# A change to a kernel

A Trainium2 kernel in raw Bass. Each change is traced through the code before it is run; then its result is given, and at the end why.

## The inputs

From the reference program:

~~~python
kernel_name = 'mk_sandwich_d1_jaxref_r8_d90a60'
_drawn_inputs = setup_inputs
def setup_inputs(seed: int=0):
    np.random.seed(seed)
    _w = jnp.asarray
    def _L0_attn_setup():
        import jax, jax.numpy as jnp
        import numpy as np
        B, S, D = (2, 256, 128)
        H, P = (16, 64)
        NUM_OUT = 128
        key = jax.random.key(seed)
        ks = jax.random.split(key, 9)
        sc = 0.05
        return {'x': jax.random.normal(ks[0], (B, S, D), jnp.float32), 'q_w': jax.random.normal(ks[1], (H, P, D), jnp.float32) * sc, 'q_b': jax.random.normal(ks[2], (H, 1, P), jnp.float32) * sc, 'k_w': jax.random.normal(ks[3], (H, P, D), jnp.float32) * sc, 'k_b': jax.random.normal(ks[4], (H, 1, P), jnp.float32) * sc, 'v_w': jax.random.normal(ks[5], (H, P, D), jnp.float32) * sc, 'v_b': jax.random.normal(ks[6], (H, 1, P), jnp.float32) * sc, 'l_w': jax.random.normal(ks[7], (NUM_OUT, P * H), jnp.float32) * sc, 'l_b': jax.random.normal(ks[8], (1, NUM_OUT), jnp.float32) * sc}
    _L0_attn_in = _L0_attn_setup()
    def _L0_ffn_setup():
        import jax, jax.numpy as jnp
        import numpy as np
        B, S, D, FF, E, L = (8, 256, 128, 512, 16, 4)
        def _unipool_layer(xt, router, W1, W2):
            logits = xt @ router
            probs = jax.nn.softmax(logits, axis=-1)
            w = jnp.max(probs, axis=-1)
            idx = jnp.argmax(probs, axis=-1)
            def body(acc, params):
                w1, w2, i = params
                h = jax.nn.silu(xt @ w1) @ w2
                sel = jnp.where(idx == i, w, 0.0)
                return (acc + sel[:, None] * h, None)
            out, _ = jax.lax.scan(body, jnp.zeros_like(xt), (W1, W2, jnp.arange(W1.shape[0])))
            return out
        key = jax.random.key(seed)
        k0, k1, k2, k3 = jax.random.split(key, 4)
        x = jax.random.normal(k0, (B, S, D), dtype=jnp.float32)
        routers = jax.random.normal(k1, (L, D, E), dtype=jnp.float32) * 0.02
        W1 = jax.random.normal(k2, (E, D, FF), dtype=jnp.float32) * 0.02
        W2 = jax.random.normal(k3, (E, FF, D), dtype=jnp.float32) * 0.02
        return {'x': x, 'routers': routers, 'W1': W1, 'W2': W2}
    _L0_ffn_in = _L0_ffn_setup()
    _d = {'L0_attn_x': _L0_attn_in['x'], 'L0_attn_q_w': _L0_attn_in['q_w'], 'L0_attn_q_b': _L0_attn_in['q_b'], 'L0_attn_k_w': _L0_attn_in['k_w'], 'L0_attn_k_b': _L0_attn_in['k_b'], 'L0_attn_v_w': _L0_attn_in['v_w'], 'L0_attn_v_b': _L0_attn_in['v_b'], 'L0_attn_l_w': _L0_attn_in['l_w'], 'L0_attn_l_b': _L0_attn_in['l_b'], 'L0_ffn_routers': _L0_ffn_in['routers'], 'L0_ffn_W1': _L0_ffn_in['W1'], 'L0_ffn_W2': _L0_ffn_in['W2']}
    _x0 = _d['L0_attn_x']
    _d['L0_attn_x'] = jax.random.normal(jax.random.fold_in(jax.random.key(seed), 1), (4, 512, 128), dtype=_x0.dtype)
    del _x0
    return _d
def setup_inputs(seed=0):
    import zlib
    import numpy as np
    out = dict(_drawn_inputs(seed))
    spreads = {}
    factors = {'L0_attn_q_b': 8.0,
     'L0_attn_k_b': 3.369,
     'L0_ffn_routers': 8.0,
     'L0_ffn_W1': 8.0,
     'L0_ffn_W2': 8.0}
    for name, (base, spread) in spreads.items():
        noise = np.random.default_rng([zlib.crc32(name.encode()), seed]).standard_normal(out[name].shape)
        drawn = base * np.exp(spread * noise) if base else spread * noise
        out[name] = jnp.asarray(drawn.astype(out[name].dtype))
    for name, factor in factors.items():
        out[name] = (out[name] * factor).astype(out[name].dtype)
    return out
~~~

## The kernel

This version passes the check below. Parts that the changes do not touch are left out, as marked.

~~~python
from contextlib import ExitStack
import concourse.bass as bass
from concourse import mybir
F32 = mybir.dt.float32
F16 = mybir.dt.float16
BF16 = mybir.dt.bfloat16
F32R = mybir.dt.float32r
I32 = mybir.dt.int32
ALU = mybir.AluOpType
ACT = mybir.ActivationFunctionType
AX_X = mybir.AxisListType.X
P = 128
LN_EPS = 1e-5
W_SCALE = 64.0
ROUND = 1.5 * 2.0 ** 23
ROW = P + 2
INVALID = 100.0
def sandwich_kernel(nc, x_in, q_w, q_b, k_w, k_b, v_w, v_b, l_w, l_b, routers, W1, W2, out):
    B, S, D = x_in.shape
    H, DH, _ = q_w.shape
    L, _, E = routers.shape
    FF = W1.shape[2]
    NT = B * S // P
    TPB = S // P
    HD = H * DH
    NPAIR = H // 2
    NP = B * NPAIR
    FC = FF // P
    NS = NT + E - 1
    GROUPS = [range(g, min(g + 8, NS)) for g in range(0, NS, 8)]
    NGR = len(GROUPS)
    GROUPS0 = [range(0, NT - TPB), range(NT - TPB, NT)]
    NGR0 = len(GROUPS0)
    HALF = 2048
# ... lines 35 to 37 left out
    rows = nc.dram_tensor("rows", [1 + NS * P, ROW], F32, kind="Internal").ap()
    ffn_out = nc.dram_tensor("ffn_out", [NT * P, ROW], F32, kind="Internal").ap()
    with ExitStack() as ctx:
        def sem(name):
            return ctx.enter_context(nc.semaphore(name))
        def sb(name, shape, dt=F32, of=ctx):
            return of.enter_context(nc.sbuf_tensor(name, shape, dt))
# ... lines 45 to 59 left out
        before = sb("before", [P, P], BF16)
        ones = sb("ones", [P, P], BF16)
        iota_b = sb("iota_b", [P, P], F16)
        iota_a = sb("iota_a", [P, NS])
# ... lines 64 to 69 left out
        wT_lo = sb("wT_lo", [P, 3, HD], F16, att)
        lwT = sb("lwT", [P, NPAIR, D], F32, att)
        brow = sb("brow", [2 * NPAIR, P], F32, att)
        bcol = sb("bcol", [P, 2 * NPAIR], F32, att)
        lb_row = sb("lb_row", [1, D], F32, att)
        lb_parts = sb("lb_parts", [1, 2, D], F32R, att)
        ones_row = sb("ones_row", [1, P], F32R, att)
        vb_all = sb("vb_all", [P, HD], F32, att)
        q_pair = sb("q_pair", [P, 2, 2, S], F16, att)
        k_pair = sb("k_pair", [P, 2, 2, S], F16, att)
        q_stack = sb("q_stack", [P, 2, 2, S], F16, att)
        k_stack = sb("k_stack", [P, 2, 2, 2, S], F16, att)
        v_sb = sb("v_sb", [P, 2, TPB, P], F32, att)
        vp = sb("vp", [P, TPB, P], F32, att)
        e_sb = tok_mem[:, 0:TPB * 2 * S].rearrange("p (t h s) -> p t h s", t=TPB, h=2)
        ctxT = sb("ctxT", [P, NPAIR, B * S], F32, att)
        w_raw = ctxT[:, 0:2, :].rearrange("p a (b j c) -> p (a b) j c", b=2, j=NPAIR)
        mx = sb("mx", [P, TPB, 2], F32, att)
        nmx = sb("nmx", [P, TPB, 2], F32, att)
        minus_sc = sb("minus_sc", [P, 1], F32, att)
        esum = sb("esum", [P, TPB, 2], F32, att)
        rsum = sb("rsum", [P, TPB, 2], F32, att)
        att_n = xn
        att.close()
        hT = sb("hT", [P, 2, FC, P])
        w1_hi = sb("w1_hi", [P, E * FF], F32R)
        w1_lo = sb("w1_lo", [P, E * FF], F32R)
        expert_m = sb("expert_m", [P, NS, E])
        xg = sb("xg", [P, NS, ROW])
        on_b = sb("on_b", [P, NS, P], F16)
        on_a = sb("on_a", [P, NS, NS], F16)
        lg = sb("lg", [P, NS, E])
        rel = sb("rel", [P, NS, E])
        cand = sb("cand", [P, NS, E])
        ex = sb("ex", [P, NS, E])
        chosen = sb("chosen", [P, NS, E], BF16)
        part = sb("part", [P, E])
        earlier = sb("earlier", [P, E], BF16)
        ranked = sb("ranked", [P, NS, E])
        first = sb("first", [P, NS, E])
        under = sb("under", [P, NS, E])
        lmax = sb("lmax", [P, NS])
        zsum = sb("zsum", [P, NS])
        weight = sb("weight", [P, NS])
        expert = sb("expert", [P, NS])
        empty = sb("empty", [P, NS])
        rank = sb("rank", [P, NS])
        tile_in = sb("tile_in", [P, NS])
        pos_a = sb("pos_a", [P, NS])
        pos_b = sb("pos_b", [P, NS])
        tiles_e = sb("tiles_e", [P, E])
        cum_e = sb("cum_e", [P, E])
        first_e = sb("first_e", [P, E])
        eid = sb("eid", [P, NS])
        beyond = sb("beyond", [P, NS])
        w_off = sb("w_off", [P, NS], I32)
        src_i = sb("src_i", [P, NS], I32)
        slot_hi = sb("slot_hi", [P, 2, P], F32R)
        slot_lo = sb("slot_lo", [P, 2, P], F32R)
        th = sb("th", [P, 2, FF])
        act_h = sb("act_h", [P, 2, FF])
        yT = sb("yT", [P, 2, P])
        tok_i = sb("tok_i", [P, NS], I32)
        rowsT = hT[:, :, :, :].rearrange("p u c k -> p u (c k)")
        got = w1_raw[:, 0:NT * ROW].rearrange("p (t d) -> p t d", d=ROW)
        ps = [ctx.enter_context(nc.psum_tensor(f"ps{i}", [P, 512], F32)) for i in range(8)]
        ps_ctx, ps_q, ps_k, ps_v = ps[4:8]
        x_loaded = [sem(f"x_loaded{b}") for b in range(B)]
        b_loaded, w_loaded, vb_loaded, ffn_loaded = sem("b_loaded"), sem("w_loaded"), sem("vb_loaded"), sem("ffn_loaded")
        router_loaded = sem("router_loaded")
        consts = sem("consts")
        ln_stat, ln_var, ln_std, ln_rstd, ln_out = sem("ln_stat"), sem("ln_var"), sem("ln_std"), sem("ln_rstd"), sem("ln_out")
        lb_hi = sem("lb_hi")
        ln_out_s = sem("ln_out_s")
        prep_T, prep_hi, prep_done = sem("prep_T"), sem("prep_hi"), sem("prep_done")
        q_ready, k_ready, v_ready = sem("q_ready"), sem("k_ready"), sem("v_ready")
        q_hi, k_hi, q_lo, k_lo = sem("q_hi"), sem("k_hi"), sem("q_lo"), sem("k_lo")
        v_out = sem("v_out")
        q_stacked, k_stacked = ([[sem(f"{m}_stacked{u}{hd}") for hd in range(2)] for u in range(2)]
                                for m in "qk")
        scores_ready, max_done, nmax_done, exp_done = sem("scores_ready"), sem("max_done"), sem("nmax_done"), sem("exp_done")
        rsum_done, vp_done, ctx_step, ctx_copied = sem("rsum_done"), sem("vp_done"), sem("ctx_step"), sem("ctx_copied")
        proj_ready, shift_ready, att_done, x1_done = sem("proj_ready"), sem("shift_ready"), sem("att_done"), sem("x1_done")
        xn_T, xn_copied, rows_written = sem("xn_T"), sem("xn_copied"), sem("rows_written")
        numbered, filled = sem("numbered"), sem("filled")
        logits0_ready, lg_copied, rel_ready, exp_ready = sem("logits0_ready"), sem("lg_copied"), sem("rel_ready"), sem("exp_ready")
        chosen_ready, ranks_ready, ranks_read = sem("chosen_ready"), sem("ranks_ready"), sem("ranks_read")
        weight_ready, on_a_ready, on_b_ready, inv_ready = sem("weight_ready"), sem("on_a_ready"), sem("on_b_ready"), sem("inv_ready")
        src_ready, w_off_ready = sem("src_ready"), sem("w_off_ready")
        route = sem("route")
        gathered = [sem(f"gathered{t}") for t in range(NS)]
        w1_hi_ready, w1_lo_pool, w1_lo_dve, lo_out = sem("w1_hi_ready"), sem("w1_lo_pool"), sem("w1_lo_dve"), sem("lo_out")
        xT_in, xT_out, h_in, th_done, h_done = sem("xT_in"), sem("xT_out"), sem("h_in"), sem("th_done"), sem("h_done")
        hT_in, hT_out, y_in, y_done = sem("hT_in"), sem("hT_out"), sem("y_in"), sem("y_done")
        yT_in, yT_out, logit_in = sem("yT_in"), sem("yT_out"), sem("logit_in")
        y_written = sem("y_written")
        slot_stat, slot_done = sem("slot_stat"), sem("slot_done")
        scattered = sem("scattered")
        got_loaded = [sem(f"got_loaded{b}") for b in range(B)]
        fin_std, fin_rstd, fin_shift = sem("fin_std"), sem("fin_rstd"), sem("fin_shift")
        fin_norm = [sem("fin_norm_v"), sem("fin_norm_s")]
        fin_ready, stored = sem("fin_ready"), sem("stored")
        block = ctx.enter_context(nc.Block())
        ps_xT, ps_yT, ps_y, ps_rank = ps[0:4]
        ps_h, ps_hT, ps_inv = ps[4:6], ps[6:8], ps[0]
        ROUTE0_STEPS, ROUTE_STEPS = 33, 65
        ROUTE_AT = [[tiles[-1] + 5 + n for n in range(8)] for tiles in GROUPS[:-1]]
        last_group = GROUPS[-2][-1] + 5
        ROUTE_AT[-1] = [last_group + n for n in (0, 0, 1, 1, 2, 3, 4, 5)]
        RANKS_AT = [at[3] for at in ROUTE_AT]
        EXP_AT = [at[0] for at in ROUTE_AT] + [NS + 99]
        ps_out = [ps_q, ps_k, ps_v, ps_ctx]
        ps_lg = [ps[1]] * (B - 1) + [ps[0]]
        EARLY_SPLITS, DVE_SPLITS = 4, 5
        NV = 2
        SC = float(DH) ** -0.5 / (W_SCALE * W_SCALE)
        PREP = [("x", b, 0) for b in range(B)] + [("w", m, g) for m in (1, 0, 2, 3) for g in range(2)]
        NPREP = len(PREP) - 2
        NLN = 3
        @block.sync
        def _(sp):
            for b in range(B):
                sp.dma_start(x_sb[:, b * TPB:(b + 1) * TPB, :], x_rows[:, b * TPB:(b + 1) * TPB, :]).then_inc(x_loaded[b], 16)
            def stack_k(u):
                for hd in range(2):
                    for half in range(2):
                        sp.dma_start(k_stack[64 * half:64 * half + 64, u, hd, :, :],
                                     k_pair[64 * hd:64 * hd + 64, u, :, :]).then_inc(k_stacked[u][hd], 16)
            def stack_q(u):
                for half, hd, hl in ((0, 0, 0), (1, 0, 1), (1, 1, 0), (0, 1, 1)):
                    sp.dma_start(q_stack[64 * half:64 * half + 64, u, hd, :],
                                 q_pair[64 * hd:64 * hd + 64, u, hl, :]).then_inc(q_stacked[u][hd], 16)
            def load_expert(e):
                sp.dma_start(w1_raw[:, bass.ds(e * FF, FF)].unsqueeze(1),
                             W1[bass.ds(e, 1), :, :].rearrange("e d f -> d e f")).then_inc(ffn_loaded, 16)
                sp.dma_start(w2_sb[:, bass.ds(e * FC * D, FC * D)].rearrange("p (c d) -> p c d", c=FC),
                             W2[bass.ds(e, 1), :, :].rearrange("e (c p) d -> p (e c) d", p=P)).then_inc(ffn_loaded, 16)
            for i in range(2):
                sp.wait_ge(k_lo, i + 1)
                stack_k(i)
                sp.wait_ge(q_lo, i + 1)
                stack_q(i)
            load_expert(0)
            with sp.Fori(1, NP // 2) as g:
                scored = [sp.to_reg(16 * g - 8), sp.to_reg(16 * g)]
                written = [sp.to_reg(2 * g + 1), sp.to_reg(2 * g + 2)]
                for u in range(2):
                    sp.wait_ge(scores_ready, scored[u])
                    sp.wait_ge(k_lo, written[u])
                    stack_k(u)
                    sp.wait_ge(q_lo, written[u])
                    stack_q(u)
                load_expert(g)
            sp.wait_ge(ctx_step, 4 * NP)
            for b in range(B):
                sp.dma_start(x_sb[:, b * TPB:(b + 1) * TPB, :], x_rows[:, b * TPB:(b + 1) * TPB, :]).then_inc(x_loaded[b], 16)
            sp.wait_ge(ffn_loaded, 32 * E)
            sp.dma_start(rows[0:1, :], w1_raw[0:1, 0:ROW]).then_inc(rows_written, 16)
            sp.dma_start(rows[1 + NT * P:1 + NS * P, :].rearrange("(t p) d -> p t d", p=P),
                         w1_raw[:, 0:(NS - NT) * ROW].rearrange("p (t d) -> p t d", d=ROW)).then_inc(rows_written, 16)
            sp.wait_ge(numbered, 1)
            sp.wait_ge(weight_ready, NGR0)
            for b in range(B):
                sp.dma_start(rows[1 + b * S:1 + (b + 1) * S, :].rearrange("(t p) d -> p t d", p=P),
                             xn[:, b * TPB:(b + 1) * TPB, :]).then_inc(rows_written, 16)
            with sp.Fori(0, L - 1) as l:
                weighted = [sp.to_reg(NGR * l + g + NGR0 + 1) for g in range(NGR)]
                sp.wait_ge(xT_in, sp.to_reg(NS * l + NS))
                for g, tiles in enumerate(GROUPS):
                    sp.wait_ge(weight_ready, weighted[g])
                    lo, hi = tiles[0], tiles[-1] + 1
                    sp.dma_start(rows[1 + lo * P:1 + hi * P, :].rearrange("(t p) d -> p t d", p=P),
                                 xg[:, lo:hi, :]).then_inc(y_written, 16)
            sp.wait_ge(scattered, 16 * NS)
            for b in range(B):
                sp.dma_start(got[:, b * TPB:(b + 1) * TPB, :],
                             ffn_out[b * S:(b + 1) * S, :].rearrange("(t p) d -> p t d", p=P)).then_inc(got_loaded[b], 16)
            for b in range(B):
                sp.wait_ge(fin_ready, b + 1)
                sp.dma_start(out_rows[:, b * TPB:(b + 1) * TPB, :], got[:, b * TPB:(b + 1) * TPB, 0:D]).then_inc(stored, 16)
            sp.wait_ge(stored, 16 * B)
        @block.gpsimd
        def _(pool):
            nc.gpsimd.memset(ident[:, :], 0.0).then_inc(consts, 1)
            nc.gpsimd.memset(eps[:, :], LN_EPS).then_inc(consts, 1)
            pool.wait_ge(consts, 2)
            nc.gpsimd.affine_select(out=ident[:, :], in_=ident[:, :], compare_op=ALU.not_equal, fill=1.0,
                                    base=0, pattern=[[-1, P]], channel_multiplier=1).then_inc(consts, 1)
            nc.gpsimd.memset(minus_sc[:, :], -SC).then_inc(consts, 1)
            g = dict(allow_small_or_imprecise_dtypes=True)
            nc.gpsimd.iota(iota_b[:, :], [[1, P]], base=0, channel_multiplier=0, **g).then_inc(consts, 1)
            nc.gpsimd.iota(iota_a[:, :], [[1, NS]], base=0, channel_multiplier=0, **g).then_inc(consts, 1)
            low_tiles = HALF // P
            nc.gpsimd.iota(label[:, 0:low_tiles], [[P, low_tiles]], base=1, channel_multiplier=1, **g).then_inc(consts, 1)
            nc.gpsimd.iota(label[:, low_tiles:NS], [[P, NS - low_tiles]], base=1 - HALF, channel_multiplier=1, **g).then_inc(consts, 1)
            nc.gpsimd.memset(one_row[:, :], 1.0).then_inc(consts, 1)
            nc.gpsimd.memset(ones[:, :], 1.0).then_inc(consts, 1)
            nc.gpsimd.memset(before[:, :], 1.0).then_inc(consts, 1)
            pool.wait_ge(consts, 11)
            nc.gpsimd.affine_select(out=before[:, :], in_=before[:, :], compare_op=ALU.is_ge, fill=0.0,
                                    base=-1, pattern=[[1, P]], channel_multiplier=-1).then_inc(consts, 1)
            pool.dma_start(router_sb[:, :].rearrange("p (l e) -> p l e", l=L),
                           routers.rearrange("l d e -> d l e")).then_inc(router_loaded, 16)
            with pool.Fori(0, NP) as i:
                for n in range(2 * TPB):
                    pool.wait_ge(max_done, 8 * i + (n + 1))
                    nc.gpsimd.tensor_tensor(nmx[:, n // 2, n % 2:n % 2 + 1], mx[:, n // 2, n % 2:n % 2 + 1],
                                            minus_sc[:, :], ALU.mult).then_inc(nmax_done, 1)
            pool.wait_ge(ctx_step, 4 * NP)
            nc.gpsimd.iota(xn[:, :, D:ROW], [[P, NT], [0, ROW - D]], base=0, channel_multiplier=1,
                           allow_small_or_imprecise_dtypes=True).then_inc(numbered, 1)
            pool.wait_ge(proj_ready, B)
            nc.gpsimd.iota(expert_m[:, :, :], [[0, NS], [1, E]], base=-E, channel_multiplier=0,
                           allow_small_or_imprecise_dtypes=True).then_inc(filled, 1)
            def gather(t):
                pool.indirect_dma_start(xg[:, t, :], None, rows, bass.IndirectOffsetOnAxis(ap=src_i[:, t:t + 1], axis=0)
                                        ).then_inc(gathered[t], 16)
            for e in range(E - DVE_SPLITS):
                pool.wait_ge(w1_hi_ready, e + 1)
                nc.gpsimd.tensor_tensor(w1_lo[:, e * FF:(e + 1) * FF], w1_raw[:, e * FF:(e + 1) * FF],
                                        w1_hi[:, e * FF:(e + 1) * FF], ALU.subtract).then_inc(w1_lo_pool, 1)
            pool.wait_ge(rows_written, 16 * (B + 2))
            pool.wait_ge(src_ready, 1)
            for t in range(NS):
                gather(t)
            with pool.Fori(0, L - 2) as l:
                pool.wait_ge(y_written, 16 * NGR * l + 16 * NGR)
                pool.wait_ge(src_ready, l + 2)
                all_in = pool.to_reg(16 * l + 32)
                for t in range(NS):
                    gather(t)
# ... lines 301 to 305 left out
            for t in range(NS):
                pool.wait_ge(slot_done, t + 1)
                pool.indirect_dma_start(ffn_out, bass.IndirectOffsetOnAxis(ap=tok_i[:, t:t + 1], axis=0),
                                        xg[:, t, :], None, bounds_check=NT * P - 1, oob_is_err=False
                                        ).then_inc(scattered, 16)
        @block.tensor
        def _(pe):
            pe.wait_ge(consts, 3)
            pe.wait_ge(b_loaded, 48)
            nb = 2 * NPAIR
            nc.tensor.transpose(ps_v[:, 0:nb], brow[:, :], ident[0:nb, 0:nb]).then_inc(prep_T, 1)
            def prepare(n):
                kind, m, g = PREP[n]
# ... lines 319 to 327 left out
                for c in range(4):
                    src_ = w_raw[:, m, 4 * g + c, :] if kind == "w" else xn[:, TPB * m + c, 0:D]
                    last = nc.tensor.transpose(ps[n % 4][:, c * P:(c + 1) * P], src_, ident[:, :])
                last.then_inc(prep_T, 1)
            for n in range(NPREP):
                prepare(n)
            PASSES = [(wT_hi, xT_hi), (wT_lo, xT_hi), (wT_hi, xT_lo)]
            def project_qk(dst, m, tok, pair):
                for n, (w, x) in enumerate(PASSES):
                    last = nc.tensor.matmul(dst[:, :], w[:, m, bass.ds(pair * P, P)], x[:, bass.ds(tok, S)],
                                            start=(n == 0), stop=(n == 2))
                return last
            def project_v(tok, pair):
                for t in range(TPB):
                    for n, (w, x) in enumerate(PASSES):
                        last = nc.tensor.matmul(ps_v[:, t * P:(t + 1) * P], x[:, bass.ds(tok + t * P, P)],
                                                w[:, 2, bass.ds(pair * P, P)], start=(n == 0), stop=(n == 2))
                return last
            def scores(i, u, kt, first):
                for hd in range(2):
                    n = 2 * kt + hd
                    if kt == 0:
                        pe.wait_ge(q_stacked[u][hd], 16 * i + (32 - 16 * u))
                        pe.wait_ge(k_stacked[u][hd], 16 * i + (32 - 16 * u))
                    if not (first and n < 4):
                        pe.wait_ge(exp_done, 8 * i + (n - 3))
                    for hl in range(2):
                        last = nc.tensor.matmul(ps[n % 4][:, :], k_stack[:, u, hd, hl, kt * P:(kt + 1) * P],
                                                q_stack[:, u, hd, :], start=(hl == 0), stop=(hl == 1))
                    last.then_inc(scores_ready, 1)
            def context(i, kt, first=False):
                if kt == 0 and not first:
                    pe.wait_ge(ctx_copied, i)
                pe.wait_ge(vp_done, 4 * i + (kt + 1))
                for hd in range(2):
                    last = nc.tensor.matmul(ps_ctx[64 * hd:64 * hd + 64, :], vp[:, kt, 64 * hd:64 * hd + 64],
                                            e_sb[:, kt, hd, :], start=(kt == 0), stop=(kt == TPB - 1))
                last.then_inc(ctx_step, 1)
            def pair_step(i, u, first=False, second=False, ahead=2):
                for kt in range(TPB):
                    scores(i, u, kt, first)
                    if ahead >= 1 and kt == 2:
                        pe.wait_ge(v_out, i + 1)
                        project_v(((i + 1) // NPAIR) * S, (i + 1) % NPAIR).then_inc(v_ready, 1)
                    if ahead >= 2 and kt == 0:
                        pe.wait_ge(k_lo, i + 2)
                        project_qk(ps_k, 1, ((i + 2) // NPAIR) * S, (i + 2) % NPAIR).then_inc(k_ready, 1)
                    if ahead >= 2 and kt == 1:
                        pe.wait_ge(q_lo, i + 2)
                        project_qk(ps_q, 0, ((i + 2) // NPAIR) * S, (i + 2) % NPAIR).then_inc(q_ready, 1)
                    if not first:
                        context(i - 1, kt, first=second)
            pe.wait_ge(prep_done, B + 2 + 1)
            project_qk(ps_k, 1, 0, 0).then_inc(k_ready, 1)
            pe.wait_ge(prep_done, B + 4 + 1)
            project_qk(ps_q, 0, 0, 0).then_inc(q_ready, 1)
            pe.wait_ge(prep_done, NPREP + 1)
            project_v(0, 0).then_inc(v_ready, 1)
            pe.wait_ge(k_lo, 1)
            project_qk(ps_k, 1, 0, 1).then_inc(k_ready, 1)
            pe.wait_ge(q_lo, 1)
            project_qk(ps_q, 0, 0, 1).then_inc(q_ready, 1)
            for n in range(NPREP, len(PREP)):
                prepare(n)
            pe.wait_ge(prep_done, len(PREP) + 1)
            pair_step(0, 0, first=True)
            pair_step(1, 1, second=True)
            with pe.Fori(1, NP // 2 - 1) as g:
                for u in range(2):
                    pair_step(2 * g + u, u)
            pair_step(NP - 2, 0, ahead=1)
            pair_step(NP - 1, 1, ahead=0)
            def project_out(b):
                pe.wait_ge(ctx_copied, NPAIR * (b + 1))
                for n in range(2):
                    nc.tensor.matmul(ps_out[b][:, :].rearrange("p (c d) -> p c d", d=D), ones_row[:, :],
                                     lb_parts[:, n, :].unsqueeze(1).broadcast_to([1, TPB, D]), start=(n == 0), stop=False)
                for c in range(TPB):
                    for j in range(NPAIR):
                        last = nc.tensor.matmul(ps_out[b][:, c * D:(c + 1) * D], ctxT[:, j, b * S + c * P:b * S + (c + 1) * P],
                                                lwT[:, j, :], start=False, stop=(j == NPAIR - 1 and c == TPB - 1))
                last.then_inc(proj_ready, 1)
            def logits(b):
                pe.wait_ge(ln_out, NV + b + 1)
                for c in range(TPB):
                    last = nc.tensor.transpose(ps[2][:, c * P:(c + 1) * P], xn[:, b * TPB + c, 0:D], ident[:, :])
                last.then_inc(xn_T, 1)
                pe.wait_ge(xn_copied, b + 1)
                for c in range(TPB):
                    j = b * TPB + c
                    last = nc.tensor.matmul(ps_lg[b][:, j * E:(j + 1) * E], rowsT[:, b % 2, c * P:(c + 1) * P],
                                            router_sb[:, 0:E], start=True, stop=True)
                return last
            project_out(0)
            for kt in range(TPB):
                context(NP - 1, kt)
            pe.wait_ge(ffn_loaded, 32 * E)
            pe.wait_ge(router_loaded, 16)
            for b in range(1, B):
                project_out(b)
                if b >= 2:
                    logits(b - 2)
            logits(B - 2).then_inc(logits0_ready, 1)
            logits(B - 1).then_inc(logits0_ready, 1)
            def count_ranks(tiles, carry, total):
                end = NS * E + E if total else (tiles[-1] + 1) * E
                by_tile = lambda j: ps_rank[:, j * E:end].rearrange("p (j e) -> p j e", e=E)
                bcast = lambda a, j: a.unsqueeze(1).broadcast_to([P, end // E - j, E])
                if carry:
                    nc.tensor.matmul(by_tile(tiles[0]), ones[:, :], bcast(earlier[:, :], tiles[0]), start=True, stop=False)
                for j in tiles:
                    last = nc.tensor.matmul(ps_rank[:, j * E:(j + 1) * E], before[:, :], chosen[:, j, :],
                                            start=(j == tiles[0] and not carry), stop=(j == tiles[-1] and not total))
                    if (j + 1) * E < end:
                        last = nc.tensor.matmul(by_tile(j + 1), ones[:, :], bcast(chosen[:, j, :], j + 1),
                                                start=False, stop=(j == tiles[-1]))
                return last
            def invert(tiles, count, last_group):
                half = len(tiles) // 2
                for j in tiles:
                    if j in (0, half):
                        pe.wait_ge(on_a_ready, 2 * count - (j == 0))
                    if j == last_group:
                        pe.wait_ge(on_b_ready, count)
                    last = nc.tensor.matmul(ps_inv[:, 0:NS], on_b[:, j, :], on_a[:, j, :], start=(j == 0), stop=(j == tiles[-1]))
                last.then_inc(inv_ready, 1)
            for g in range(NGR0):
                pe.wait_ge(chosen_ready, g + 1)
                if g > 0:
                    pe.wait_ge(ranks_read, g)
                count_ranks(GROUPS0[g], g > 0, g == NGR0 - 1).then_inc(ranks_ready, 1)
            invert(range(NT), 1, GROUPS0[-1][0])
            OG = 8
            offs = [pe.alloc_register(f"w_off{t}") for t in range(2 * OG)]
            def experts(l, final=False):
                base = l * NS
                pe.wait_ge(w_off_ready, l + 1)
                first_in = pe.to_reg(16 * l + 16)
                off = {}
                for s in range(-1, NS + (2 if final else 4)):
                    if (s + 1) % OG == 0 and s + 1 < NS:
                        lo, hi = s + 1, min(s + 1 + OG, NS)
                        half = (lo // OG) % 2 * OG
                        pe.load(offs[half:half + hi - lo], w_off[0:1, lo:hi])
                        for t in range(lo, hi):
                            off[t] = pe.snap(offs[half + t - lo], min_val=0, max_val=(E - 1) * FF)
                    t = s
                    if 0 <= t < NS:
                        pe.wait_ge(lo_out, base + (t + 1))
                        if t >= 2:
                            pe.wait_ge(h_done, base + (t - 1))
                        for n, (rows_t, w) in enumerate(((slot_hi, w1_hi), (slot_lo, w1_hi), (slot_hi, w1_lo))):
                            last = nc.tensor.matmul(ps_h[t % 2][:, :], rows_t[:, t % 2, :], w[:, bass.ds(off[t], FF)],
                                                    start=(n == 0), stop=(n == 2))
                        last.then_inc(h_in, 1)
                    t = s + 1
                    if t < NS:
                        pe.wait_ge(gathered[t], first_in if t == 0 else 16 * l + 16)
                        if t > 0:
                            pe.wait_ge(lo_out, base + t)
                        nc.tensor.transpose(ps_xT[:, 0:P], xg[:, t, 0:D], ident[:, :]).then_inc(xT_in, 1)
                    t = s - 1
                    if 0 <= t < NS:
                        pe.wait_ge(h_done, base + (t + 1))
                        if t >= 2:
                            pe.wait_ge(hT_out, base + (t - 1))
                        for c in range(FC):
                            last = nc.tensor.transpose(ps_hT[t % 2][:, c * P:(c + 1) * P],
                                                       act_h[:, t % 2, c * P:(c + 1) * P], ident[:, :])
                        last.then_inc(hT_in, 1)
                    t = s - 2
                    if 0 <= t < NS:
                        pe.wait_ge(hT_out, base + (t + 1))
                        if t > 0:
                            pe.wait_ge(y_done, base + t)
                        for c in range(FC):
                            last = nc.tensor.matmul(ps_y[:, 0:D], hT[:, t % 2, c, :],
                                                    w2_sb[:, bass.ds(off[t] + c * D, D)], start=(c == 0), stop=(c == FC - 1))
                        last.then_inc(y_in, 1)
                    if final:
                        continue
                    t = s - 4
                    if 0 <= t < NS:
                        pe.wait_ge(yT_out, base + (t + 1))
                        if t > 0:
                            pe.wait_ge(lg_copied, base + t + NGR0)
                        nc.tensor.matmul(ps_yT[:, P:P + E], yT[:, t % 2, :], router_sb[:, bass.ds((l + 1) * E, E)],
                                         start=True, stop=True).then_inc(logit_in, 1)
                    t = s - 3
                    if 0 <= t < NS:
                        pe.wait_ge(y_done, base + (t + 1))
                        nc.tensor.transpose(ps_yT[:, 0:P], xg[:, t, 0:D], ident[:, :]).then_inc(yT_in, 1)
                    for g in range(NGR - 1):
                        if s == RANKS_AT[g] + 1:
                            ranks(l, g)
            def ranks(l, g):
                pe.wait_ge(chosen_ready, NGR * l + g + NGR0 + 1)
                if g > 0:
                    pe.wait_ge(ranks_read, (NGR - 1) * l + g + NGR0 - 1)
                count_ranks(GROUPS[g], g > 0, g == NGR - 1).then_inc(ranks_ready, 1)
            pe.wait_ge(w1_lo_pool, E - DVE_SPLITS)
            pe.wait_ge(w1_lo_dve, DVE_SPLITS)
            with pe.Fori(0, L - 1) as l:
                experts(l)
                ranks(l, NGR - 1)
                invert(range(NS), l + 2, GROUPS[-1][0])
            experts(L - 1, final=True)
        @block.scalar
        def _(act):
            for m, (dst, bias) in enumerate(((0, q_b), (NPAIR, k_b))):
                act.dma_start(brow[dst:dst + NPAIR, :], bias.rearrange("(j r) o p -> j (r o p)", r=2)).then_inc(b_loaded, 16)
            act.dma_start(lb_row[:, :], l_b).then_inc(b_loaded, 16)
            for m, w in enumerate((q_w, k_w, v_w)):
                act.dma_start(w_raw[:, m], w.rearrange("(j r) p d -> (r p) j d", r=2)).then_inc(w_loaded, 16)
            act.dma_start(w_raw[:, 3], l_w.rearrange("o (j p) -> o j p", p=P)).then_inc(w_loaded, 16)
            act.dma_start(vb_all[:, :], v_b.rearrange("h o p -> o (h p)").broadcast_to([P, HD])).then_inc(vb_loaded, 16)
            act.wait_ge(consts, 2)
            def sqrt(k):
                act.wait_ge(ln_var, k + 1)
                if k == 0:
                    sl = slice(0, NT)
                else:
                    b_ = (k - 1) // 2 if k <= 2 * B else k - 2 * B - 1
                    sl = slice(TPB * b_, TPB * b_ + TPB)
                nc.scalar.activation(std[:, sl], meanvar[:, sl, 1], ACT.Sqrt, bias=eps[:, 0:1]).then_inc(ln_std, 1)
            nc.scalar.activation(first_sqrt[:, :], eps[:, :], ACT.Sqrt)
            sqrt(0)
            act.wait_ge(shift_ready, 1)
            for b in range(NV, B):
                for t in range(TPB * b, TPB * b + TPB):
                    last = nc.scalar.activation(xn[:, t, 0:D], x_sb[:, t, :], ACT.Identity, bias=shift[:, t:t + 1],
                                                scale=rstd[:, t:t + 1])
                last.then_inc(ln_out_s, 1)
            for n, (kind, m, g) in enumerate(PREP[:NPREP]):
                act.wait_ge(prep_T, n + 2)
                if kind == "w":
                    nc.scalar.activation(wT_hi[:, m, 512 * g:512 * g + 512], ps[n % 4][:, :], ACT.Copy,
                                         scale=W_SCALE).then_inc(prep_hi, 1)
                else:
                    nc.scalar.activation(xT_hi[:, S * m:S * m + S], ps[n % 4][:, :], ACT.Copy).then_inc(prep_hi, 1)
            def high(dst, u, src_, ready, done, stacked, i, col):
                act.wait_ge(ready, i + 1)
                if stacked is not None:
                    for hd in range(2):
                        act.wait_ge(stacked[u][hd], 16 * i - 16 * u)
                nc.scalar.activation(dst[:, u, 0, :], src_[:, :], ACT.Identity, bias=bcol[:, bass.ds(col, 1)]).then_inc(done, 1)
            def k_high(i, u, pair, first=False):
                high(k_pair, u, ps_k, k_ready, k_hi, None if first else k_stacked, i, pair + NPAIR)
            def q_high(i, u, pair, first=False):
                high(q_pair, u, ps_q, q_ready, q_hi, None if first else q_stacked, i, pair)
            def copy_context(i):
                act.wait_ge(ctx_step, 4 * i + 4)
                flat = ctxT[:, :, :].rearrange("p j t -> p (j t)")
                nc.scalar.activation(flat[:, bass.ds((i % NPAIR) * (B * S) + (i // NPAIR) * S, S)], ps_ctx[:, :],
                                     ACT.Copy).then_inc(ctx_copied, 1)
            def pair_step(i, u, first=False, project=True):
                for kt in range(TPB):
                    if not first:
# ... lines 586 to 600 left out
            for i in range(2):
                k_high(i, i, i, first=True)
                q_high(i, i, i, first=True)
            pair_step(0, 0, first=True)
            pair_step(1, 1)
            with act.Fori(1, NP // 2 - 1) as g:
# ... lines 607 to 611 left out
            def copy_rows(b):
                act.wait_ge(xn_T, b + 1)
                nc.scalar.activation(rowsT[:, b % 2, :], ps[2][:, :], ACT.Copy).then_inc(xn_copied, 1)
            def normalise(b):
                sqrt(2 * b + 1)
                act.wait_ge(shift_ready, b + 2)
                for t in range(TPB * b, TPB * b + TPB):
                    last = nc.scalar.activation(att_n[:, t, 0:D], ps_out[b][:, (t % TPB) * D:(t % TPB + 1) * D], ACT.Identity,
                                                bias=shift[:, t:t + 1], scale=rstd[:, t:t + 1])
                last.then_inc(att_done, 1)
                if b == B - 1:
                    copy_rows(b - 1)
                sqrt(2 * b + 2)
# ... lines 625 to 629 left out
            def exponentials(tiles, count):
                act.wait_ge(rel_ready, count)
                sl = slice(tiles[0], tiles[-1] + 1)
                nc.scalar.activation(ex[:, sl, :], rel[:, sl, :], ACT.Exp).then_inc(exp_ready, 1)
            def split_high(e):
                nc.scalar.activation(w1_hi[:, e * FF:(e + 1) * FF], w1_raw[:, e * FF:(e + 1) * FF], ACT.Copy
                                     ).then_inc(w1_hi_ready, 1)
# ... lines 637 to 650 left out
            def experts(l, final=False):
                base = l * NS
                for s in range(-1, NS + (2 if final else 4)):
# ... lines 654 to 666 left out
                    if 0 <= t < NS:
                        act.wait_ge(hT_in, base + (t + 1))
                        if t >= 2:
                            act.wait_ge(y_in, base + (t - 1))
                        nc.scalar.activation(hT[:, t % 2, :, :].rearrange("p c k -> p (c k)"), ps_hT[t % 2][:, :],
                                             ACT.Copy).then_inc(hT_out, 1)
                    t = s - 2
# ... lines 674 to 692 left out
            with act.Fori(0, L - 1) as l:
                experts(l)
                exponentials(GROUPS[NGR - 1], NGR * l + NGR + NGR0)
            experts(L - 1, final=True)
            for b in range(B):
                sl = slice(TPB * b, TPB * b + TPB)
# ... lines 699 to 707 left out
        def _(dve):
            def variance(k, rows_of, tiles):
                for t in tiles:
                    last = nc.vector.bn_stats(stats[:, t, :], rows_of(t))
                last.then_inc(ln_stat, 1)
                dve.wait_ge(ln_stat, B + k)
                for t in tiles:
                    last = nc.vector.bn_aggr(meanvar[:, t, :], stats[:, t, :])
                last.then_inc(ln_var, 1)
            def inverse(k, tiles):
                dve.wait_ge(ln_std, k + 1)
                sl = slice(tiles[0], tiles[-1] + 1)
                nc.vector.reciprocal(rstd[:, sl], std[:, sl]).then_inc(ln_rstd, 1)
                dve.wait_ge(ln_rstd, k + 1)
            def aggregate(b):
                dve.wait_ge(ln_stat, b + 1)
                for t in range(TPB * b, TPB * b + TPB):
                    last = nc.vector.bn_aggr(meanvar[:, t, :], stats[:, t, :])
                return last
# ... lines 727 to 754 left out
            def low(dst, u, src_, hi, done, col, i):
                dve.wait_ge(hi, i + 1)
                nc.vector.scalar_tensor_tensor(out=dst[:, u, 1, :], in0=src_[:, :], scalar=bcol[:, bass.ds(col, 1)],
                                               in1=dst[:, u, 0, :], op0=ALU.add, op1=ALU.subtract).then_inc(done, 1)
            def values(i, u, pair):
                dve.wait_ge(v_ready, i + 1)
                nc.vector.scalar_tensor_tensor(
                    out=v_sb[:, u, :, :], in0=ps_v[:, :].rearrange("p (t c) -> p t c", t=TPB), scalar=1.0 / W_SCALE,
                    in1=vb_all[:, bass.ds(pair * P, P)].unsqueeze(1).broadcast_to([P, TPB, P]),
                    op0=ALU.mult, op1=ALU.add).then_inc(v_out, 1)
            def scale_values(i, u, kt):
                dve.wait_ge(exp_done, 8 * i + (2 * kt + 2))
                nc.vector.reciprocal(rsum[:, kt, :], esum[:, kt, :]).then_inc(rsum_done, 1)
                dve.wait_ge(rsum_done, 4 * i + (kt + 1))
                nc.vector.tensor_tensor(vp[:, kt, :].rearrange("p (h c) -> p h c", h=2),
                                        v_sb[:, u, kt, :].rearrange("p (h c) -> p h c", h=2),
                                        rsum[:, kt, :].unsqueeze(2).broadcast_to([P, 2, DH]),
                                        ALU.mult).then_inc(vp_done, 1)
# ... lines 773 to 798 left out
            for n in range(NPREP, len(PREP)):
                _, m, g = PREP[n]
                dve.wait_ge(prep_T, n + 2)
                nc.vector.tensor_copy(lwT[:, 4 * g:4 * g + 4, :].rearrange("p a b -> p (a b)"),
                                      ps[n % 4][:, :]).then_inc(prep_done, 1)
            pair_step(0, 0, first=True)
            pair_step(1, 1)
            with dve.Fori(1, NP // 2 - 1) as g:
# ... lines 807 to 831 left out
            def step(ins, base):
                count[0] += 1
                ins.then_inc(route, 1)
                dve.wait_ge(route, base + count[0])
            def pair(one, other, base):
                one.then_inc(route, 1)
                count[0] += 1
                step(other, base)
            V = nc.vector
            def best(n, sl, base, lgs, rels, all_real=False):
# ... lines 842 to 855 left out
                elif n == 3:
                    V.tensor_tensor(chosen[:, sl, :], expert_m[:, sl, :], expert[:, sl].unsqueeze(2).broadcast_to([P, w, E]),
                                    ALU.is_equal).then_inc(chosen_ready, 1)
            def weights(sl, base, rels, rows_):
                dve.wait_ge(exp_ready, rels)
                step(V.tensor_reduce(zsum[:, sl], ex[:, sl, :], AX_X, ALU.add), base)
                step(V.reciprocal(weight[:, sl], zsum[:, sl]), base)
                V.tensor_scalar(rows_[:, sl, D + 1], weight[:, sl], 0.5, None, ALU.mult).then_inc(weight_ready, 1)
            def places(n, sl, base, reads, counts, all_real=False):
                if n == 0:
                    dve.wait_ge(ranks_ready, counts)
                    V.tensor_tensor(ranked[:, sl, :], ps_rank[:, sl.start * E:sl.stop * E].rearrange("p (j e) -> p j e", e=E),
                                    chosen[:, sl, :], ALU.mult).then_inc(ranks_read, 1)
                    dve.wait_ge(ranks_read, reads)
                    step(V.tensor_reduce(rank[:, sl], ranked[:, sl, :], AX_X, ALU.add), base)
# ... lines 871 to 879 left out
            def one_hots(sl):
                for j in range(sl.start, sl.stop):
                    last = V.tensor_scalar(on_b[:, j, :], iota_b[:, :], pos_b[:, j:j + 1], label[:, j:j + 1],
                                           ALU.is_equal, ALU.mult)
                return last
            def finish(sl, base, counts, l, all_real=False):
                n = sl.stop
                dve.wait_ge(ranks_ready, counts)
                pair(V.tensor_tensor(ranked[:, sl, :], ps_rank[:, sl.start * E:sl.stop * E].rearrange("p (j e) -> p j e", e=E),
                                     chosen[:, sl, :], ALU.mult),
                     V.tensor_scalar(tiles_e[:, :], ps_rank[:, NS * E:], (P - 1) / 2.0, 1.0 / P, ALU.add, ALU.mult), base)
                pair(V.tensor_reduce(rank[:, sl], ranked[:, sl, :], AX_X, ALU.add),
# ... lines 892 to 896 left out
                pair(V.scalar_tensor_tensor(out=pos_b[:, sl], in0=tile_in[:, sl], scalar=-float(P), in1=rank[:, sl],
                                            op0=ALU.mult, op1=ALU.add),
                     V.tensor_tensor(first[:, 0:n, :], chosen[:, 0:n, :], first_e[:, :].unsqueeze(1).broadcast_to([P, n, E]),
                                     ALU.mult), base)
                if all_real:
# ... lines 902 to 947 left out
            def carry(sl, base, start):
                step(V.tensor_reduce(part[:, :], chosen[:, sl, :].rearrange("p j e -> p e j"), AX_X, ALU.add), base)
                step(V.tensor_copy(earlier[:, :], part[:, :]) if start else
                     V.tensor_tensor(earlier[:, :], earlier[:, :], part[:, :], ALU.add), base)
            def low_part(base, t):
                dve.wait_ge(xT_out, base + (t + 1))
                if t >= 2:
                    dve.wait_ge(h_in, base + (t - 1))
                V.tensor_tensor(slot_lo[:, t % 2, :], ps_xT[:, 0:P], slot_hi[:, t % 2, :], ALU.subtract).then_inc(lo_out, 1)
            def route_step(l, g, n):
                sl = slice(GROUPS[g][0], GROUPS[g][-1] + 1)
                base = ROUTE0_STEPS + ROUTE_STEPS * l
                c = NGR * l + g + NGR0 + 1
                if n < 4:
                    best(n, sl, base, NS * l + GROUPS[g][-1] + NGR0 + 1, c)
                elif n == 4:
                    weights(sl, base, c, xg)
                else:
                    places(n - 5, sl, base, (NGR - 1) * l + g + NGR0, c)
                    if n == 5:
                        carry(sl, base, g == 0)
# ... lines 969 to 971 left out
            for g, tiles in enumerate(GROUPS0):
                sl = slice(tiles[0], tiles[-1] + 1)
                for n in range(4):
                    best(n, sl, 0, g + 1, g + 1, all_real=True)
                if g < NGR0 - 1:
                    for n in range(2):
                        places(n, sl, 0, g + 1, g + 1, all_real=True)
                        if n == 0:
                            carry(sl, 0, g == 0)
            places(2, slice(0, GROUPS0[-1][0]), 0, 0, 0)
            for g, tiles in enumerate(GROUPS0):
                weights(slice(tiles[0], tiles[-1] + 1), 0, g + 1, xn)
            finish(sl, 0, NGR0, 0, all_real=True)
            assert count[0] == ROUTE0_STEPS, count[0]
            for e in range(E - DVE_SPLITS, E):
# ... lines 987 to 989 left out
            with dve.Fori(0, L - 1) as l:
# ... lines 991 to 995 left out
                assert count[0] == ROUTE_STEPS, count[0]
            experts(L - 1, final=True)
            order = [0, 1, 3, 2]
            def fin_inverse(b):
                sl = slice(TPB * b, TPB * b + TPB)
                dve.wait_ge(fin_std, b + 1)
                V.reciprocal(rstd[:, sl], std[:, sl]).then_inc(fin_rstd, 1)
                dve.wait_ge(fin_rstd, order.index(b) + 1)
                if b % 2:
                    V.scalar_tensor_tensor(out=shift[:, sl], in0=got[:, sl, D], scalar=-1.0, in1=rstd[:, sl],
                                           op0=ALU.mult, op1=ALU.mult).then_inc(fin_shift, 1)
            def fin_normalise(b):
                for t in range(TPB * b, TPB * b + TPB):
                    last = V.tensor_scalar(got[:, t, 0:D], got[:, t, 0:D], got[:, t, D:D + 1], rstd[:, t:t + 1],
                                           ALU.subtract, ALU.mult)
                last.then_inc(fin_norm[0], 1)
            def fin_add(b):
                sl = slice(TPB * b, TPB * b + TPB)
                dve.wait_ge(fin_norm[b % 2], b // 2 + 1)
                V.tensor_tensor(got[:, sl, 0:D], got[:, sl, 0:D], x_sb[:, sl, :], ALU.add).then_inc(fin_ready, 1)
# ... lines 1016 to 1024 left out
_INS = ["L0_attn_x", "L0_attn_q_w", "L0_attn_q_b", "L0_attn_k_w", "L0_attn_k_b", "L0_attn_v_w", "L0_attn_v_b",
        "L0_attn_l_w", "L0_attn_l_b", "L0_ffn_routers", "L0_ffn_W1", "L0_ffn_W2"]
def kernel(**inputs):
# ... lines 1028 to 1032 left out
    for name in _INS:
        a = np.ascontiguousarray(inputs[name])
        arrays[f"in_{name}"] = a
        args.append(nc.dram_tensor(f"in_{name}", a.shape, mybir.dt.from_np(a.dtype), kind="ExternalInput").ap())
    x = arrays["in_L0_attn_x"]
    args.append(nc.dram_tensor("out", x.shape, F32, kind="ExternalOutput").ap())
# ... lines 1039 to 1042 left out
~~~

## The check

Each version is built for the chip and then run in the instruction-level simulator with its race detector on. The run must end, and the outputs must be finite and agree with the reference within bounds. A version can fail by a data race, a semaphore race, a deadlock, NaN or inf, wrong values, a read of memory that it has not written, or a refusal by the build. The simulator fills memory that was never written with NaN and refuses most reads of bytes that still belong to an earlier tile. The race detector takes semaphore waits and drains, with what follows from them, as order. Queue order serves between TensorE's matmuls and transposes, except in the row-tile case below; on another engine it does not order a compute instruction's write after an earlier compute instruction's read, whatever the distance. It also counts as data races, when nothing orders them, two engines on one PSUM bank and 32-partition quadrant, reads included; two matmuls from different row tiles of one tiling mode into one bank and quadrant; and two Pool instructions in which different Q7 cores both read or both write the same 16 partitions, the cores being counted from each operand's start partition. A wait on an engine's compute instruction covers its earlier compute instructions. Most reads of SBUF or PSUM bytes last written under another tensor's name are refused, padding included.

## Change 1, to the kernel above

~~~diff
--- before.py
+++ after.py
@@ -182,6 +182,7 @@
         ps_lg = [ps[1]] * (B - 1) + [ps[0]]
         EARLY_SPLITS, DVE_SPLITS = 4, 5
         NV = 2
+        WARM = 10
         SC = float(DH) ** -0.5 / (W_SCALE * W_SCALE)
         PREP = [("x", b, 0) for b in range(B)] + [("w", m, g) for m in (1, 0, 2, 3) for g in range(2)]
         NPREP = len(PREP) - 2
@@ -451,6 +452,8 @@
                         pe.wait_ge(on_b_ready, count)
                     last = nc.tensor.matmul(ps_inv[:, 0:NS], on_b[:, j, :], on_a[:, j, :], start=(j == 0), stop=(j == tiles[-1]))
                 last.then_inc(inv_ready, 1)
+                for n in range(WARM):
+                    nc.tensor.matmul(ps_hT[1][:, :], on_b[:, 0, :], on_b[:, 0:4, :].rearrange("p j b -> p (j b)"), start=True, stop=True)
             for g in range(NGR0):
                 pe.wait_ge(chosen_ready, g + 1)
                 if g > 0:
~~~

### Trace

1. Hunk 1 adds `WARM = 10`, a Python constant. Hunk 2 appends ten matmuls to `invert`, after `last.then_inc(inv_ready, 1)`. They write all of `ps_hT[1]`, with `on_b[:, 0, :]` stationary and `on_b[:, 0:4, :]` moving. No wait or increment is added.

2. Shapes. B = 4, S = 512, so NT = 16, TPB = 4, NS = 16 + 15 = 31. GROUPS are 0-7, 8-15, 16-23, 24-30 (NGR = 4); GROUPS0 are 0-11 and 12-15 (NGR0 = 2). `invert` runs once before the loop and once in each of l = 0, 1, 2, giving 40 extra matmuls.

3. Is each operand legal? Both are F16 in SBUF on 128 partitions. Stationary is 128 columns; moving is 4 × 128 = 512 contiguous columns. The output is 512 fp32 = 2 KiB, exactly one bank. `n` is a loop variable local to `invert`, and no closure uses it. Legal.

4. Which bank? `ps_hT = ps[6:8]`, so `ps_hT[1]` is ps[7]. `ps_ctx, ps_q, ps_k, ps_v = ps[4:8]` makes it `ps_v` too, and `ps_out[2]` is `ps_v`. Candidates for conflict are the batch 2 projection and the hT copies. `ps_inv` and `ps_xT` are ps[0], `ps_rank` is ps[3], and `ps_h` is ps[4:6].

5. First call: can ACT or DVE still be reading ps[7] for batch 2? ACT `normalise(2)` reads `ps_out[2]`, then increments `att_done`. PE `logits(2)` has `pe.wait_ge(ln_out, NV + b + 1)` = 5, and `logits(3)` waits for 6. The DVE lines that wait on `att_done` and raise `ln_out` are left out, but these normalised rows come from `att_n` of that batch. The visible ACT order also helps: for b = 3, `normalise` follows batch 2's reads on ACT and ends with `copy_rows(b - 1)`, whose `xn_copied` increment PE awaits with `pe.wait_ge(xn_copied, b + 1)` in `logits(2)`. The wait for 3 covers ACT's earlier batch 2 reads. DVE's statistics reads precede the one-hots on DVE, and PE awaits `on_b_ready`, which covers them. Closed for the first call.

6. In-loop calls: is ACT's last hT copy finished? Odd t uses ps[7]; the last is t = 29. PE, before the w2 matmuls of t = 30 (s = 32), has `pe.wait_ge(hT_out, base + (t + 1))` = base + 31, and for t = 29 base + 30. Both precede `ranks(l, NGR - 1)` and `invert`. For l = 0 the count is 31, for l = 1 it is 62, for l = 2 it is 93. All copies are done before the warm writes.

7. Can the next ACT reader of ps[7] meet the warm writes? The copy for t = 1 waits `hT_in` at next base + 2, incremented by a PE transpose issued after the warm matmuls. That wait covers earlier PE work. Transpose against warm matmul is TensorE against TensorE with full-array operands, which queue order serves.

8. Does anything change in the data? The warm products stay in ps[7]; transposes of hT cover all 512 columns (FC = 4 blocks of 128) before ACT reads. Every warm matmul has `start=True`, so no old value is added. Values of `on_b` are 0 or labels of magnitude at most 2048; a sum of 128 products stays below 6e8, finite. The bank already held set written-bits from earlier tiles, so the following transposes meet no new kind of state.

9. Are tiles 0 to 3 of `on_b` written at the first warm read? `invert(range(NT), ...)` has already read j = 0 to 3 as stationary behind `on_a_ready` and `on_b_ready` waits. The same bytes under the same name are read again, so no unwritten memory is met.

10. The changed lifetime: warm reads come after the `inv_ready` increment, so a DVE wait on `inv_ready` no longer covers all reads of `on_b`. Could DVE overwrite `on_b[:, 0:4]` too early? The next writer of tiles 0-7 is layer l's group 0 at route step n = 7, via `places(2, ...)`. Route step n = 5 runs `places(0, ...)`, with `dve.wait_ge(ranks_ready, counts)` and counts = 4l + 0 + 2 + 1. For l = 0 that is 3; only two increments occur before the first `invert`, so the third comes from PE `ranks(0, 0)`, issued after the warm matmuls. For l = 1 it is 7 against 6 earlier, and for l = 2 it is 11 against 10. Each such wait covers the warm reads. The bodies at n = 2 are partly left out, but they follow n = 0 on DVE. The final layer runs no routing.

11. Semaphores: no increment moves, so counts for `inv_ready` and others hold. The warm matmuls wait on nothing, so no deadlock arises; they only delay PE.

12. Forecast: no fault was found. The riskiest new access is the late read of `on_b[:, 0:4, :]` after `inv_ready`, closed by `dve.wait_ge(ranks_ready, counts)`. Next is the write of ps[7], closed by PE's `hT_out` waits. The version should pass.

Verdict before the run: it passes the check (chance of passing: 95 in 100).

### Result

The version passed the check.

## Why change 1 passed

A near version read memory that it had not written, or went out of bounds:

~~~text
RuntimeError: Attempt to read data for sbuf tensor chosen (id: 59) accessed memory that's potentially conflicting with
  - ctxT (line 44, 
~~~

From that version to this one:

~~~diff
--- before.py
+++ after.py
@@ -454,5 +454,5 @@
                 last.then_inc(inv_ready, 1)
                 for n in range(WARM):
-                    nc.tensor.matmul(ps_hT[1][:, 0:NS * E], ones[:, :], chosen[:, :, :].rearrange("p j e -> p (j e)"), start=True, stop=True)
+                    nc.tensor.matmul(ps_hT[1][:, :], on_b[:, 0, :], on_b[:, 0:4, :].rearrange("p j b -> p (j b)"), start=True, stop=True)
             for g in range(NGR0):
                 pe.wait_ge(chosen_ready, g + 1)
~~~

The easiest place to break was the first call, `invert(range(NT), 1, GROUPS0[-1][0])`. It runs when only the 16 real tiles (`NT`) of 31 (`NS`) have routing data. The warm matmuls read `on_b[:, 0, :]` and `on_b[:, 0:4, :]`. Those tiles lie inside the range that `invert` has just consumed through `on_b[:, j, :]`, behind its waits.

The near version read `chosen[:, :, :]`, all 31 tiles, in the same place. Before that call the printed `best` writes `chosen[:, sl, :]` only for `GROUPS0`, tiles 0 to 15. Tiles 16 to 30 still hold bytes of the closed attention tensors, and the message names `chosen` against `ctxT`. The deciding rule comes from the check and the message: most reads of bytes last written under another tensor's name are refused, and this matmul's read of `chosen` is one.

Two later risks close in the code. The warm reads follow the `inv_ready` increment, but `dve.wait_ge(ranks_ready, counts)` asks for 3, 7 and 11, and only 2, 6 and 10 increments precede the first three calls of `invert`; after the fourth call only the final layer follows, which runs no routing. Writes to `ps_hT[1]` in the loop follow PE's waits on `hT_out` up to base + 31, and the next ACT copy waits on `hT_in` from a later PE transpose.

On a chip. No chip run of this version is shown, and a pass in the simulator leaves that open.

The trace in hindsight. The forecast was right. Step 9 decided it, together with step 10. Step 9 has one false detail: it says j = 0 to 3 were read "behind `on_a_ready` and `on_b_ready` waits". In the first call `on_b_ready` is awaited only at j = 12, so tiles 0 to 3 are read after `on_a_ready` alone; the warm matmuls follow both waits, so the conclusion stands. Step 5 says that `normalise` for b = 3 ends with `copy_rows(b - 1)`, but the printed code calls `sqrt(2 * b + 2)` after it; the copy still follows ACT's batch 2 reads, so nothing hangs on this. The counts 40, 31, 62, 93 and 3, 7, 11 recount correctly. Step 5 leans partly on left-out DVE lines for the batch 2 reads of ps[7], and step 10 on the partly left-out `places`. The pass settles both doubts for the simulator only.

To carry over. When filler matmuls reuse existing buffers as operands, check at the earliest call that every index they read is already written under that name, and that the next writer is ordered after the filler, for example by a wait on the last filler matmul or on a compute instruction that its engine issued after it, not just by one on the earlier increment.
